# A change to a kernel

A Trainium2 kernel in Tile for eight cores. Each change is traced through the code before it is run; then its result is given, and at the end why.

## The inputs

From the reference program:

~~~python
kernel_name = 'mk_xattn_seq_d1_seqx_r2_4d67ff'
~~~

The reference program's inputs, by name, type and shape, before any split over the cores:

~~~text
x: bfloat16 [8, 224, 512]
ctx_1024: bfloat16 [8, 750, 512]
L0_xattn_Wq: bfloat16 [512, 512]
L0_xattn_bq: bfloat16 [512]
L0_xattn_Wk: bfloat16 [512, 512]
L0_xattn_bk: bfloat16 [512]
L0_xattn_Wv: bfloat16 [512, 512]
L0_xattn_bv: bfloat16 [512]
L0_xattn_Wo: bfloat16 [512, 512]
L0_xattn_bo: bfloat16 [512]
L0_xattn_gamma: bfloat16 [512]
L0_xattn_beta: bfloat16 [512]
~~~

## The kernel

This version passes the check below.

~~~python
import numpy as np
from concourse import mybir
import concourse.bass as bass
from concourse.replica_groups import get_dma_mask_from_physical, logical_to_physical_core_id
from concourse.libnrt import PhysicalAddress
BF = mybir.dt.bfloat16
F32 = mybir.dt.float32
ACT = mybir.ActivationFunctionType
ALU = mybir.AluOpType
B8 = ("core_a", "core_b", "hbm")
def input_shard_spec():
    return {"x": (B8, None, None), "ctx_1024": (B8, None, None)}
def kernel(tc, ins, outs):
    nc = tc.nc
    x, ctx = ins["x"], ins["ctx_1024"]
    out = outs[0]
    Wq, Wk, Wv, Wo = (ins["L0_xattn_W" + n] for n in "qkvo")
    bq, bk, bv, bo = (ins["L0_xattn_b" + n] for n in "qkvo")
    gamma, beta = ins["L0_xattn_gamma"], ins["L0_xattn_beta"]
    H, D, NK, KT = 16, 32, 750, 6
    QO, QN = (0, 128), (128, 96)
    OVER = KT * 128 - NK
    PIECES = ((0, 0, 512), (1, 0, 256), (1, 256, 512))
    MK = 4
    SLOT = 2304
    SCALE = 1.0 / float(np.sqrt(np.float32(D)))
    with (
        tc.tile_pool(name="sb", bufs=1) as sb,
        tc.tile_pool(name="work", bufs=2) as wk,
        tc.tile_pool(name="psS", bufs=3, space=bass.MemoryType.PSUM) as psS,
        tc.tile_pool(name="psP", bufs=2, space=bass.MemoryType.PSUM) as psP,
    ):
        c2 = ctx[:, :, :].rearrange("b s d -> (b s) d")
        x2 = x[:, :, :].rearrange("b s d -> (b s) d")
        cT = sb.tile([128, 4, KT * 128], BF, name="cT")
        xT = sb.tile([128, 4, 224], BF, name="xT")
        WT = {n: sb.tile([128, 4, 512], BF, name="WT" + n) for n in "qkvo"}
        xin = sb.tile([128, 2, 512], BF, name="xin")
        w0 = {n: sb.tile([128, 512], BF, name="w0" + n) for n in "qk"}
        brow = sb.tile([8, 128], BF, name="brow")
        for i, bb in enumerate((bq, bk)):
            nc.gpsimd.dma_start(out=brow[4 * i : 4 * i + 4, :], in_=bb[:].rearrange("(t p) -> t p", p=128))
        nc.sync.dma_start(out=w0["k"][:], in_=Wk[0:128, :])
        nc.scalar.dma_start(out=xin[:, 0, :], in_=x2[0:128, :])
        nc.scalar.dma_start(out=xin[0:96, 1, :], in_=x2[128:224, :])
        nc.sync.dma_start(out=w0["q"][:], in_=Wq[0:128, :])
        for i, lo in enumerate((0, 256, NK - 256)):
            nc.sync.dma_start_transpose(out=cT[:, :, 256 * i : 256 * i + 256], in_=c2[lo : lo + 256, :])
        nc.sync.dma_start_transpose(out=WT["k"][:, :, 128:512], in_=Wk[128:512, :])
        nc.sync.dma_start_transpose(out=WT["q"][:, :, 128:512], in_=Wq[128:512, :])
        nc.sync.dma_start_transpose(out=WT["v"][:], in_=Wv[:, :])
        bvb = sb.tile([128, 512], BF, name="bvb")
        gab = sb.tile([128, 512], BF, name="gab")
        beb = sb.tile([128, 512], BF, name="beb")
        nc.sync.dma_start(out=bvb[:], in_=bv[:].partition_broadcast(128))
        nc.sync.dma_start_transpose(out=WT["o"][:], in_=Wo[:, :])
        nc.sync.dma_start(out=gab[:], in_=gamma[:].partition_broadcast(128))
        nc.sync.dma_start(out=beb[:], in_=beta[:].partition_broadcast(128))
        nc.scalar.preload_act_table_set("natural_log_exp_and_others")
        warm = sb.tile([128, 512], BF, name="warm")
        nc.vector.memset(warm[:], 0.0)
        ident = sb.tile([128, 128], BF, name="ident")
        nc.gpsimd.memset(ident[:], 0.0)
        nc.gpsimd.affine_select(
            out=ident[:], in_=ident[:], compare_op=ALU.not_equal, fill=1.0, base=0,
            pattern=[[-1, 128]], channel_multiplier=1,
        )
        bor = sb.tile([128, 512], BF, name="bor")
        e0 = sb.tile([128, 128], BF, name="e0")
        nc.gpsimd.memset(bor[:], 0.0)
        nc.gpsimd.memset(e0[:], 0.0)
        nc.gpsimd.memset(e0[0:1, :], 1.0)
        nc.gpsimd.dma_start(out=bor[0:1, :], in_=bo[:].unsqueeze(0))
        ones = sb.tile([128, 2, 32], BF, name="ones")
        nc.vector.memset(ones[:], 1.0)
        nc.vector.memset(ones[0:OVER, 1, :], 0.0)
        every = [sb.tile([n, 8, 512], BF, name=f"every{c}") for c, n in enumerate(QN)]
        for e in every:
            nc.gpsimd.memset(e[:], 0.0)
        Va = sb.tile([128, KT, 512], BF, name="Va")
        P = sb.tile([128, 4 * KT, 4, 224], BF, name="P")
        KTt = sb.tile([128, 4, KT * 128], BF, name="KTt")
        QT = sb.tile([128, 4, 224], BF, name="QT")
        bias = sb.tile([128, 8], F32, name="bias")
        epst = sb.tile([128, 1], F32, name="epst")
        nc.vector.memset(epst[:], 1e-5)
        R = sb.tile([128, 4, 224], F32, name="R")
        OT = sb.tile([128, 4, 224], BF, name="OT")
        wps = psP.tile([128, 512], F32, name="mm")
        for i in range(5):
            nc.tensor.matmul(wps[:], warm[:, 0:128], warm[:], start=True, stop=True)
        def t_x():
            ps = psP.tile([128, 4, 224], BF, name="mm")
            for a in range(2):
                n = QN[a]
                for c in range(4):
                    nc.tensor.transpose(
                        ps[:, c, QO[a] : QO[a] + n], xin[0:n, a, c * 128 : (c + 1) * 128], ident[0:n, 0:n]
                    )
            nc.vector.tensor_copy(xT[:, 0:2, :], ps[:, 0:2, :])
            nc.scalar.copy(xT[:, 2:4, :], ps[:, 2:4, :])
        def t_w0(n):
            ps = psP.tile([128, 4, 128], BF, name="mm")
            for c in range(4):
                nc.tensor.transpose(ps[:, c, :], w0[n][:, c * 128 : (c + 1) * 128], ident[:])
            nc.vector.tensor_copy(WT[n][:, :, 0:128], ps[:])
        def t_bias():
            ps = psP.tile([128, 16], BF, name="mm")
            nc.tensor.transpose(ps[:, 0:8], brow[:], ident[0:8, 0:8])
            nc.vector.tensor_copy(bias[:], ps[:, 0:8])
        def q_proj(m):
            ps = psP.tile([128, 224], F32, name="mm")
            for c in range(4):
                nc.tensor.matmul(
                    ps[:], WT["q"][:, c, m * 128 : (m + 1) * 128], xT[:, c, :], start=(c == 0), stop=(c == 3)
                )
                yield 224
            nc.vector.tensor_scalar(QT[:, m, :], ps[:], bias[:, m : m + 1], None, ALU.add)
        def k_proj(m, lo, n):
            ps = psP.tile([128, n], F32, name="mm")
            ks = slice(lo, lo + n)
            for c in range(4):
                nc.tensor.matmul(
                    ps[:], WT["k"][:, c, m * 128 : (m + 1) * 128], cT[:, c, ks], start=(c == 0), stop=(c == 3)
                )
                yield n
            nc.vector.tensor_scalar(KTt[:, m, ks], ps[:], bias[:, 4 + m : 5 + m], None, ALU.add)
        def v_proj(kt):
            ps = psP.tile([128, 512], F32, name="mm")
            for c in range(4):
                nc.tensor.matmul(
                    ps[:], cT[:, c, kt * 128 : (kt + 1) * 128], WT["v"][:, c, :], start=(c == 0), stop=(c == 3)
                )
                yield 512
            nc.vector.tensor_tensor(Va[:, kt, :], ps[:], bvb[:], ALU.add)
            if kt == MK:
                nc.gpsimd.memset(Va[0:OVER, kt, :], 0.0)
        def s_unit(m, lo, hi, o=0, n=224):
            k = hi - lo
            ps = [psS.tile([128, 2, 512], F32, name="S") for _ in range(2)]
            for kt in range(lo, hi):
                for j in range(4):
                    r = slice(32 * j, 32 * j + 32)
                    nc.tensor.matmul(
                        ps[j // 2][:, j % 2, (kt - lo) * n : (kt - lo + 1) * n],
                        KTt[r, m, kt * 128 : (kt + 1) * 128],
                        QT[r, m, o : o + n],
                        start=True,
                        stop=True,
                    )
            for h in range(2):
                nc.scalar.activation(
                    P[:, m * KT + lo : m * KT + hi, 2 * h : 2 * h + 2, o : o + n].rearrange("p i j q -> p j i q"),
                    ps[h][:, :, 0 : k * n].rearrange("p j (i q) -> p j i q", q=n),
                    ACT.Exp,
                    scale=SCALE,
                )
        accs = {}
        def late_psum():
            return psS.tile([128, 2, 512], F32, name="S")[:, 0, :]
        def pv(m, o=0, n=224, late=False):
            acc = late_psum() if late else psP.tile([128, 512], F32, name="mm")
            acc = acc[:, 0 : 2 * n].rearrange("p (z q) -> p z q", z=2)
            accs[m, o] = acc
            summed = Zs.get(m)
            passes = [(0, kt) for kt in range(KT)] + ([(1, None)] if summed else [(1, kt) for kt in range(KT) if kt != MK])
            passes += [(1, MK)]
            for i, (z, kt) in enumerate(passes):
                for j in range(4):
                    h = 4 * m + j
                    if kt is None:
                        p = summed[:, j, o : o + n]
                    else:
                        p = P[:, m * KT + kt, j, o : o + n]
                    nc.tensor.matmul(
                        acc[32 * j : 32 * j + 32, z, :],
                        ones[:, int(kt == MK), :] if z else Va[:, kt, 32 * h : 32 * h + 32],
                        p,
                        start=(i == 0),
                        stop=(kt == KT - 1 or i == len(passes) - 1),
                        skip_group_check=True,
                    )
                yield n
        Zs = {}
        def psum_pool(m, u):
            if u == 0:
                Zs[m] = wk.tile([128, 4, 224], BF, name="za")
            i = m * KT + 2 * u
            if u == 0:
                nc.gpsimd.tensor_tensor(Zs[m][:], P[:, i], P[:, i + 1], ALU.add)
            elif u == 1:
                b = wk.tile([128, 4, 224], BF, name="zb")
                nc.gpsimd.tensor_tensor(b[:], P[:, i], P[:, i + 1], ALU.add)
                nc.vector.tensor_tensor(Zs[m][:], Zs[m][:], b[:], ALU.add)
            else:
                nc.vector.tensor_tensor(Zs[m][:], Zs[m][:], P[:, i + 1], ALU.add)
        def norm(m, o=0, n=224):
            acc = accs[m, o]
            r = R[:, m, o : o + n]
            nc.scalar.activation(r, acc[:, 1, :], ACT.Ln)
            nc.scalar.activation(r, r, ACT.Exp, scale=-1.0)
            nc.vector.tensor_tensor(OT[:, m, o : o + n], acc[:, 0, :], r, ALU.mult)
        ys, zs = {}, {}
        def out_proj(ch, ms, first=False, last=False):
            n, o = QN[ch], QO[ch]
            if first:
                zs[ch] = late_psum()
            z = zs[ch][0:n, :]
            if first:
                nc.tensor.matmul(z, ident[0:n, 0:n], xin[0:n, ch, :], start=True, stop=False)
                nc.tensor.matmul(z, e0[:, 0:n], bor[:], start=False, stop=False)
            for m in ms:
                nc.tensor.matmul(z, OT[:, m, o : o + n], WT["o"][:, m, :], start=False, stop=(last and m == ms[-1]))
        def layernorm(ch):
            n = QN[ch]
            z = zs[ch][0:n, :]
            st = wk.tile([128, 6], F32, name="st")
            mv = wk.tile([128, 2], F32, name="mv")
            rs = wk.tile([128, 1], F32, name="rs")
            t = wk.tile([128, 512], F32, name="t")
            nc.vector.bn_stats(st[0:n], z)
            nc.vector.bn_aggr(mv[0:n], st[0:n])
            nc.scalar.activation(rs[0:n], mv[0:n, 1:2], ACT.Ln, bias=epst[0:n])
            nc.scalar.activation(rs[0:n], rs[0:n], ACT.Exp, scale=-0.5)
            nc.vector.scalar_tensor_tensor(t[0:n], z, mv[0:n, 0:1], gab[0:n], ALU.subtract, ALU.mult)
            y = sb.tile([n, 512], BF, name=f"y{ch}")
            ys[ch] = y
            for _, a, b in (p for p in PIECES if p[0] == ch):
                nc.vector.scalar_tensor_tensor(y[:, a:b], t[0:n, a:b], rs[0:n], beb[0:n, a:b], ALU.mult, ALU.add)
        E = mybir.EngineType
        def run(g):
            for _ in g:
                pass
        def chain(*gs):
            for g in gs:
                yield from g
        def fill(g, budget):
            while budget > 0:
                c = next(g, None)
                if c is None:
                    return
                budget -= c
        with tc.manual_schedule(engines={E.PE, E.Activation, E.DVE}):
            t_w0("k")
            t_x()
            t_w0("q")
            t_bias()
            run(q_proj(0))
            run(k_proj(0, 0, 256))
            order = [k_proj(0, 256, 256), k_proj(0, 512, 256), k_proj(1, 0, 384), k_proj(1, 384, 384), q_proj(1), v_proj(0), k_proj(2, 0, 384), k_proj(2, 384, 384)]
            order += [q_proj(2), v_proj(1), k_proj(3, 0, 384), k_proj(3, 384, 384), q_proj(3), v_proj(2), v_proj(3)]
            order += [v_proj(4), v_proj(5), pv(0), pv(1)]
            g = chain(*order)
            sums = []
            for m in range(4):
                for u in range(3):
                    s_unit(m, 2 * u, 2 * u + 2)
                    fill(g, SLOT)
                    if m < 3:
                        sums.append((m, u))
                    if len(sums) > 2:
                        psum_pool(*sums.pop(0))
            for q in sums:
                psum_pool(*q)
            run(g)
            norm(0)
            norm(1)
            run(pv(2, 0, 128, late=True))
            norm(2, 0, 128)
            out_proj(0, [0], first=True)
            run(pv(3, 0, 128))
            norm(3, 0, 128)
            out_proj(0, [1, 2])
            run(pv(2, 128, 96, late=True))
            norm(2, 128, 96)
            out_proj(0, [3], last=True)
            layernorm(0)
            run(pv(3, 128, 96))
            norm(3, 128, 96)
            out_proj(1, [0, 1, 2], first=True)
            out_proj(1, [3], last=True)
            layernorm(1)
        with tc.collective(replica_groups=[list(range(8))], shared_outs=[e[:] for e in every], sems=len(PIECES)) as cc:
            for arm in tc.SwitchCoreId([E.Pool], n=128):
                base = arm.logical - arm.logical % 8
                rank = arm.logical % 8
                phys = [logical_to_physical_core_id(base + r) for r in range(8)]
                if rank == 0:
                    cc.wait_entry_barrier(synchronizes=[e[:] for e in every])
                    total = sum(get_dma_mask_from_physical(p, phys[0]).bit_count() for p in phys[1:])
                    for (ch, a, b), sem in zip(PIECES, cc.sems):
                        cc.wait_inc(sem, total, acquire=[every[ch][:, :, a:b]])
                else:
                    to = PhysicalAddress.from_phys(phys[0])
                    for (ch, a, b), sem in zip(PIECES, cc.sems):
                        cc.remote_dma(
                            every[ch][:, rank, a:b], ys[ch][:, a:b], remote_sem=sem, pid=to.pnc, routing_id=to.rid,
                            dma_engine_mask=get_dma_mask_from_physical(phys[rank], phys[0]),
                        )
        for ch, a, b in PIECES:
            o, n = QO[ch], QN[ch]
            if a == 0:
                nc.scalar.dma_start(out=out[0, o : o + n, :], in_=ys[ch][:])
            nc.sync.dma_start(out=out[1:8, o : o + n, a:b].rearrange("r p f -> p r f"), in_=every[ch][:, 1:8, a:b])
~~~

## The check

Each version is built for the chip and then run in the instruction-level simulator with its race detector on. The run must end, and the outputs must be finite and agree with the reference within bounds. A version can fail by a data race, a semaphore race, a deadlock, NaN or inf, wrong values, a read of memory that it has not written, or a refusal by the build. The simulator fills memory that was never written with NaN and refuses most reads of bytes that still belong to an earlier tile. Tile gives a tile its slot at its first write; tiles of one tag take their slots in the order in which the code first writes them, while other ready work may be reordered; a deadlock over slots is found when the kernel is built.

## Change 1, to the kernel above

~~~diff
--- before.py
+++ after.py
@@ -75,8 +75,8 @@
         nc.vector.memset(ones[:], 1.0)
         nc.vector.memset(ones[0:OVER, 1, :], 0.0)
         every = [sb.tile([n, 8, 512], BF, name=f"every{c}") for c, n in enumerate(QN)]
-        for e in every:
-            nc.gpsimd.memset(e[:], 0.0)
+        nc.gpsimd.memset(every[0][:, 1:8, :], 0.0)
+        nc.vector.memset(every[1][:, 1:8, :], 0.0)
         Va = sb.tile([128, KT, 512], BF, name="Va")
         P = sb.tile([128, 4 * KT, 4, 224], BF, name="P")
         KTt = sb.tile([128, 4, KT * 128], BF, name="KTt")
@@ -182,18 +182,20 @@
                     )
                 yield n
         Zs = {}
-        def psum_pool(m, u):
-            if u == 0:
-                Zs[m] = wk.tile([128, 4, 224], BF, name="za")
-            i = m * KT + 2 * u
-            if u == 0:
-                nc.gpsimd.tensor_tensor(Zs[m][:], P[:, i], P[:, i + 1], ALU.add)
-            elif u == 1:
-                b = wk.tile([128, 4, 224], BF, name="zb")
-                nc.gpsimd.tensor_tensor(b[:], P[:, i], P[:, i + 1], ALU.add)
-                nc.vector.tensor_tensor(Zs[m][:], Zs[m][:], b[:], ALU.add)
-            else:
-                nc.vector.tensor_tensor(Zs[m][:], Zs[m][:], P[:, i + 1], ALU.add)
+        Zb = {}
+        def z_sum(U):
+            for m in range(3):
+                i, k = m * KT, U - 3 * m
+                if k == 1:
+                    Zs[m] = wk.tile([128, 4, 224], BF, name="za")
+                    nc.vector.tensor_tensor(Zs[m][:], P[:, i], P[:, i + 1], ALU.add)
+                elif k == 2:
+                    Zb[m] = wk.tile([128, 4, 224], BF, name="zb")
+                    nc.gpsimd.tensor_tensor(Zb[m][:], P[:, i + 2], P[:, i + 3], ALU.add)
+                elif k == 3:
+                    nc.vector.tensor_tensor(Zs[m][:], Zs[m][:], P[:, i + 5], ALU.add)
+                elif k == 4:
+                    nc.vector.tensor_tensor(Zs[m][:], Zs[m][:], Zb[m][:], ALU.add)
         def norm(m, o=0, n=224):
             acc = accs[m, o]
             r = R[:, m, o : o + n]
@@ -251,17 +253,11 @@
             order += [q_proj(2), v_proj(1), k_proj(3, 0, 384), k_proj(3, 384, 384), q_proj(3), v_proj(2), v_proj(3)]
             order += [v_proj(4), v_proj(5), pv(0), pv(1)]
             g = chain(*order)
-            sums = []
             for m in range(4):
                 for u in range(3):
                     s_unit(m, 2 * u, 2 * u + 2)
                     fill(g, SLOT)
-                    if m < 3:
-                        sums.append((m, u))
-                    if len(sums) > 2:
-                        psum_pool(*sums.pop(0))
-            for q in sums:
-                psum_pool(*q)
+                    z_sum(3 * m + u)
             run(g)
             norm(0)
             norm(1)
~~~

### Trace

**Step 1. The diff, hunk by hunk.**
- Hunk 1: the two full `nc.gpsimd.memset(e[:], 0.0)` become a Pool memset of `every[0][:, 1:8, :]` and a VectorE memset of `every[1][:, 1:8, :]`. Row 0 of both tiles is no longer written locally.
- Hunk 2: `psum_pool(m, u)` becomes `z_sum(U)`. It uses tags `za` and `zb` of pool `work` (`bufs=2`), indices into `P`, and the new dictionary `Zb`. The first write of `Zs[m]` moves from `nc.gpsimd` to `nc.vector`.
- Hunk 3: the queue `sums`, with its lag and its flush after the loop, becomes one call `z_sum(3 * m + u)` after each `fill(g, SLOT)`.

**Step 2. Does anything read row 0 of `every`?** The output store reads `every[ch][:, 1:8, a:b]`. The remote writes go to `every[ch][:, rank, a:b]` with rank 1 to 7. Only `shared_outs=[e[:] for e in every]`, `acquire=[every[ch][:, :, a:b]]` and `synchronizes=[e[:] ...]` name row 0, and none of them moves its data. How the builder treats an acquire over unwritten bytes is not printed. The memset of `every[1]` is a plain VectorE write to SBUF, which is legal.

**Step 3. Are the sums right?** For m = 0 the calls act at U = 1, 2, 3, 4:
- U=1: `P[0] + P[1]`, written by the unit at U=0.
- U=2: `Zb = P[2] + P[3]`, written by the unit at U=1.
- U=3: adds `P[5]`, written by the unit at U=2.
- U=4: adds `Zb[0]`.

`P[4]` is kt = 4 = `MK`, which `passes += [(1, MK)]` adds with the masked ones. For m = 1, U runs 4 to 7; for m = 2, 7 to 10. U reaches 11, so every part is called. All operands are bf16 tiles in SBUF with matching shapes [128, 4, 224]. The arithmetic is complete.

**Step 4. Does `pv` find `Zs`?** `summed = Zs.get(m)` runs when the generator starts. `Zs[0]` is set at U=1 and `Zs[1]` at U=4. The tick at which `pv(0)` starts has to be counted, and the slots of `za` depend on the same count.

**Step 5. Running the fills.** Costs are k_proj 1024 (256 wide) or 1536 (384 wide), q_proj 896, v_proj 2048, pv with a sum 8 × 224 = 1792. Cumulative ends in `order`: 1024, 2048, 3584, 5120, 6016 (q1), 8064 (v0), 9600, 11136, 12032 (q2), 14080 (v1), 15616, 17152, 18048 (q3), 20096 (v2), 22144 (v3), 24192 (v4), 26240 (v5), 28032 (pv0), 29824 (pv1).

Each fill goes on until at least 2304 is consumed:
- U0 ends at 2432, U1 at 4736, U2 at 7040, U3 at 9600.
- U4 ends at 12032, U5 at 14464, U6 at 16768.
- U7 ends at 19072, after two matmuls of v2.
- U8 ends at 21632, U9 at 24192 (v4's four matmuls).
- U10 ends at 26688, two passes into pv0.
- U11 ends at 29152, having finished pv0 and begun pv1.

So `pv(0)` starts in U10 and `Zs.get(0)` succeeds. Its pass over `summed` is number 6 of 0 to 7, and is issued in U11.

**Step 6. Who frees the slot for `Zs[2]`?** Tag `za` has two slots. `Zs[0]` takes one at U=1 and `Zs[1]` the other at U=4. `Zs[2]` is first written at U=7 by `nc.vector.tensor_tensor(Zs[m][:], P[:, i], P[:, i + 1], ALU.add)`. It needs the slot of `Zs[0]`, whose last reader is the pv(0) matmul issued in U11. VectorE therefore has to wait at its U=7 position for a TensorE instruction from U=11.

**Step 7. Can TensorE reach that matmul while VectorE waits?** The block is `tc.manual_schedule(engines={E.PE, E.Activation, E.DVE})`, whose name and engine set say that these three keep the written order. The evacuation of v2, `nc.vector.tensor_tensor(Va[:, kt, :], ps[:], bvb[:], ALU.add)`, follows v2's last `yield`, so it is issued in fill U8, behind the `Zs[2]` write.

Tag `mm` in `psP` has two slots. The evacuation of q3 was issued in U7 when v2 began, so v2 and v3 can hold the two slots. v4 then needs v2's slot, which only the v2 evacuation frees. v4 precedes pv(0) in TensorE's order. Even without the PSUM limit, pv(0) pass 2 reads `Va[:, 2, ...]`, which the same evacuation writes.

The cycle is: VectorE `Zs[2]` write → pv(0) pass 6 → v4 and `Va` 2 → VectorE evacuation of v2 → `Zs[2]` write.

**Step 8. Why does the passing code not meet this?** Its `Zs[2]` also needs the slot of `Zs[0]`. In that code `sums` holds two items after U=8. At m = 3 nothing is appended, so `len(sums) > 2` is false for U=9 to 11. Item 6, the first write of `Zs[2]`, is issued at U=8 on `nc.gpsimd`, so only Pool waits for pv(0). Items 7 and 8, with the VectorE additions, come in `for q in sums` after the loop, behind the evacuations of v2 to v4 and pv(0)'s matmuls. The difference is thus exactly the engine and the place that hunks 2 and 3 alter.

**Step 9. Could another path break the cycle?** No other tile uses `za`, and nothing before pv(0) releases `Zs[0]`: the U=3 and U=4 additions are accessors too, but pv(0) still reads later. Tag `zb` is harmless, since `Zb[0]` is last read at U=4, long before `Zb[2]` is written at U=8. Reordering VectorE would escape the cycle, but the manual schedule includes `E.DVE`.

**Step 10. Weighing.** The slot cycle follows from fixed program order and does not depend on timing, and slot deadlocks are found when the kernel is built, before any run. The unwritten row 0 of `every` is a lesser doubt that would come later. The forecast is a deadlock over the two slots of `za`.

Verdict before the run: it deadlocks (chance of passing: 5 in 100).

### Result

The version deadlocked.

~~~text
concourse.bass_interp.DeadlockException: Deadlock detected!
Tile za_400 (needed by I-401, InstTensorTensor from kernel.py::191) is waiting for a slot of tag 'za' (without tag= or offset=, a tile's tag is its name) of pool 'work' (bufs=2); all of that tag's slots are held by za_257, za_330.
Tile mm_437 (needed by I-438, InstMatmult from kernel.py::131) is waiting for a slot of tag 'mm' (without tag= or offset=, a tile's tag is its name) of pool 'psP' (bufs=2); all of that tag's slots are held by mm_396, mm_417.
If the tiles on a line above must be live at the same time, raise bufs= for their tag or give some of them another tag.
Core 0, ins I-416, InstTensorTensor from kernel.py::135 deadlocked waiting for instruction I-401, InstTensorTensor from kernel.py::191 to start in instruction I-416
Core 0, ins I-436, InstTensorTensor from kernel.py::135 deadlocked waiting for instruction I-416, InstTensorTensor from kernel.py::135 to start in instruction I-436
Core 0, ins I-439, InstMatmult from kernel.py::131 deadlocked waiting for instruction I-438, InstMatmult from kernel.py::131 to start in instruction I-439
Core 0, ins I-440, InstMatmult from kernel.py::131 deadlocked waiting for instruction I-439, InstMatmult from kernel.py::131 to start in instruction I-440
Core 0, ins I-442, InstTensorTensor from kernel.py::196 deadlocked waiting for instruction I-401, InstTensorTensor from kernel.py::191 to complete in instruction I-442
Core 0, ins I-442, InstTensorTensor from kernel.py::196 deadlocked waiting for instruction I-436, InstTensorTensor from kernel.py::135 to start in instruction I-442
Core 0, ins I-445, InstMatmult from kernel.py::144 deadlocked waiting for instruction I-441, InstMatmult from kernel.py::131 to start in instruction I-445
Core 0, ins I-446, InstMatmult from kernel.py::144 deadlocked waiting for instruction I-445, InstMatmult from kernel.py::144 to start in instruction I-446
[cut]
~~~

## Trying a fix

Steps 6 and 7 found it: za_400 is `Zs[2]`, za_257 and za_330 are `Zs[0]` and `Zs[1]`, I-401 is the VectorE write, I-416 v2's evacuation, mm_437 v4's accumulator. All three sums overlap, so each needs its own slot.

~~~diff
--- before.py
+++ after.py
@@ -188,5 +188,5 @@
                 i, k = m * KT, U - 3 * m
                 if k == 1:
-                    Zs[m] = wk.tile([128, 4, 224], BF, name="za")
+                    Zs[m] = sb.tile([128, 4, 224], BF, name=f"za{m}")
                     nc.vector.tensor_tensor(Zs[m][:], P[:, i], P[:, i + 1], ALU.add)
                 elif k == 2:
~~~

Three separate tags in `sb` let the write of `Zs[2]` start without waiting for pv(0), so v2's evacuation follows and v4 gets its `mm` slot. The pools grow by one tile, 1792 bytes per partition, to roughly 125 KiB, well below 208 KiB. Tag `zb` reuses a slot last read at U=4. The remaining doubt is row 0 of `every`, unwritten but named by the barrier and `acquire=`; the store never reads it, so this weighs little. Chance of passing: 88 in 100.

The patched version passed the check.

The run confirms that the slot wait was the fault and that unwritten row 0 of `every` does not trouble the check; the patched version was not run on a chip. The patch cures the fault for the check with no added order, and keeps all of the change at a cost of 1792 bytes per partition. Returning the first write of `Zs[2]` to Pool and the VectorE additions into it to after the loop is another place, untried.

## Why change 1 failed

The rule, which the message states, is that a tile waits while all slots of its tag are held. It decides the case because the wait sits on an engine kept in written order.

Before the change, the first write of `Zs[2]` was on `nc.gpsimd`, outside the manual schedule, so the Pool memset of `Va[0:OVER, kt, :]` that pv(0) needs could go ahead of it. The VectorE additions into `Zs[2]` came after the loop.

On a chip. The build stops while the instructions are being ordered, so no program exists and nothing reaches a chip.

The trace in hindsight. The forecast was right, and by the true cause. Steps 6 and 7 decided it, and the recount of step 5 agrees with every printed end, from 2432 to 29152. Step 8 is loose in saying that only Pool waits for pv(0) without asking what else Pool must run: pv(0) reads what the memset of `Va[0:OVER, kt, :]` writes, so the earlier code also relies on Pool being outside the manual schedule.

Step 7 read written-order behaviour from the name `tc.manual_schedule`; the message's "to start" chain supports it. Step 2's doubt about unwritten row 0 of `every` under `acquire` is settled for the check: the patched version keeps those memsets and passes. Step 9's view that `zb` is harmless is borne out, since the patched version leaves `zb` at its two slots.

To carry over. When a change moves a tile's first write onto an engine kept in written order, or to an earlier place on such an engine, find the last reader of the tile whose slot it takes, and check whether that reader depends on something the same engine does later.
